# A change to a kernel

A Trainium2 kernel in raw Bass. Each change is traced through the code before it is run; then its result is given, and at the end why.

## The inputs

From the reference program:

~~~python
kernel_name = 'mk_decoder_postln_d1_seqx_r8_6a964c'
~~~

The reference program's inputs, by name, type and shape:

~~~text
x: float32 [4, 256, 256]
fside_BxS2xS2_0: float32 [4, 256, 256]
ctx_1024: float32 [4, 256, 128]
L0_attn_Lambda_unconstrained_re: float32 [32]
L0_attn_Lambda_im: float32 [32]
L0_attn_B_re: float32 [32, 256]
L0_attn_B_im: float32 [32, 256]
L0_attn_C_re: float32 [256, 32]
L0_attn_C_im: float32 [256, 32]
L0_attn_D: float32 [256]
L0_attn_log_Delta: float32 [64]
L0_ffn_gate_up_proj: float32 [8, 352, 256]
L0_ffn_down_proj: float32 [8, 256, 176]
L0_ffn_router_w: float32 [8, 256]
~~~

## The kernel

This version passes the check below. Parts that the changes do not touch are left out, as marked.

~~~python
from contextlib import ExitStack
import math
import concourse.bass as bass
from concourse import mybir
F32 = mybir.dt.float32
F32R = mybir.dt.float32r
BF16 = mybir.dt.bfloat16
I32 = mybir.dt.int32
U32 = mybir.dt.uint32
ALU = mybir.AluOpType
ACT = mybir.ActivationFunctionType
AX = mybir.AxisListType
P = 128
B = 4
S = 256
D = 256
TT = S // P
DC = D // P
# ... lines 19 to 21 left out
E = 8
H = 176
GU = 2 * H
# ... lines 25 to 27 left out
GUQ = GUW // 4
# ... lines 29 to 35 stand in the diff
NEG_BIAS = 0.01
# ... lines 37 to 44 left out
def decoder_block(nc, x, xT, wT, dwT, bT, c1, c2, params, d_rows, guT, dpT, out):
    with ExitStack() as ctx:
        def sb(name, shape, dt=F32):
            return ctx.enter_context(nc.sbuf_tensor(name, shape, dt))
        def sem(name):
            return ctx.enter_context(nc.semaphore(name))
        ps_gu = ctx.enter_context(nc.psum_tensor("ps_gu", [P, BANKS, 512], F32))
        ps_a = ctx.enter_context(nc.psum_tensor("ps_a", [P, 512], F32))
        ps_s = ctx.enter_context(nc.psum_tensor("ps_s", [P, 512], F32))
# ... lines 54 to 61 stand in the diff
        c1_raw, c2_raw = sb("c1_raw", [P, D]), sb("c2_raw", [P, D])
        cw1, cw2 = sb("cw1", [P, D]), sb("cw2", [P, D])
        d_raw, d_plus1 = sb("d_raw", [P, D]), sb("d_plus1", [P, D])
# ... lines 65 to 69 left out
        ident, ones = sb("ident", [P, P]), sb("ones", [P, P])
# ... lines 71 to 75 left out
        signs = sb("signs", [P, 3])
# ... lines 77 to 90 stand in the diff
        xs, ws = sb("xs", [P, DC, S]), sb("ws", [P, DC, 2 * I2])
        qmax, qsc, qinv = sb("qmax", [P, 4]), sb("qsc", [P, 4]), sb("qinv", [P, 4])
# ... lines 93 to 109 stand in the diff
        gap, half_tanh = sb("gap", [P, TT]), sb("half_tanh", [P, TT])
        one_hot = sb("one_hot", [P, 2, TT, E])
        both, apart = sb("both", [P, TT, E]), sb("apart", [P, TT, E])
        combine = sb("combine", [P, TT, E])
# ... lines 114 to 119 stand in the diff
        l_uf, l_ut, l_w, l_dw = (sem(n) for n in ("l_uf", "l_ut", "l_w", "l_dw"))
        consts_ready, cw_ready, gul_ready, gul2_ready, dph_ready, dpl_ready = (
            sem(n) for n in ("consts_ready", "cw_ready", "gul_ready", "gul2_ready", "dph_ready", "dpl_ready"))
        delta_ready, ln_ready, decay_log_ready, decay_ready, cycles_ready, trig_ready, table_ready = (
            sem(n) for n in ("delta_ready", "ln_ready", "decay_log_ready", "decay_ready", "cycles_ready",
                             "trig_ready", "table_ready"))
        dve_chain, act_chain, pool_chain = sem("dve_chain"), sem("act_chain"), sem("pool_chain")
        guh_ready = sem("guh_ready")
        (p_done, z_ready, zc_ready, zs_ready, y_done, ures_ready, var1_ready, rstd1_ready, x1_ready, x1T_done,
         w_max_done, ratio_ready, smooth_ready, xs_ready, ws_ready, xsT_done, wsT_done, qsx_ready, qsw_ready,
         xqr_ready, wqr_ready, xqT_done, wqT_done, xq_ready, wq_ready, h_done, rows_done, rows_ready,
# ... lines 131 to 165 stand in the diff
                sp.dma_start(w_feat[:], wT[b].rearrange("(c p) o -> p c o", p=P)).then_inc(l_w, 16)
            def load_down(b):
                if b > 0:
                    sp.wait_ge(as2_ready, b)
                sp.dma_start(dw_feat[:], dwT[b]).then_inc(l_dw, 16)
            def store(b, t):
                sp.wait_ge(y3_ready, b * TT + t + 1)
                sp.dma_start(out[b, t * P:(t + 1) * P], y3[:, t]).then_inc(stored[t], 16)
            sp.dma_start(par[:], params).then_inc(l_par, 16)
            load_tokens(0)
            sp.dma_start(c1_raw[:], c1).then_inc(l_c, 16)
            sp.dma_start(c2_raw[:], c2).then_inc(l_c, 16)
# ... lines 178 to 190 stand in the diff
                    load_gate_up(b + 2)
# ... lines 192 to 196 left out
            for t in range(TT):
                sp.wait_ge(stored[t], 16 * (B + 1))
        @block.tensor
        def _(pe):
# ... lines 201 to 204 left out
            def gate_up(b, k):
                t, e = divmod(k, E)
                if k == 0:
                    pe.wait_ge(x2hi_ready, b + 1)
                    pe.wait_ge(x2lo_ready, b + 1)
# ... lines 210 to 217 stand in the diff
                for c in range(DC):
                    tok, col = slice(t * P, (t + 1) * P), slice(lo + e * GU, E + (e + 1) * GU)
                    last = split_matmul(ps_gu[:, k % BANKS, lo:E + GU], x2_hi[:, c, tok], x2_lo[:, c, tok],
# ... lines 221 to 227 left out
            def hid_transpose(b, t, g):
# ... lines 229 to 243 stand in the diff
                    pe.wait_ge(moe_read, b * TT + t)
                for c in range(lo, hi):
                    last = split_matmul(ps_out[:, 0:D], hid_hi[:, c], hid_lo[:, c], dp_hi[:, c], dp_lo[:, c],
# ... lines 247 to 249 left out
            def transpose_to(dst, src, done):
                for i, block_ in enumerate(src):
                    last = pe.transpose(dst[:, i * P:(i + 1) * P], block_, ident[:])
                last.then_inc(done, 1)
            def blocks(a, rows, cols):
                return [a[:, r, c * P:(c + 1) * P] for c in range(cols) for r in range(rows)]
            def row_broadcast(dst, columns, done):
                for i in range(2):
                    last = pe.transpose(dst[:, i * P:(i + 1) * P], columns[:, i:i + 1].broadcast_to([P, P]), ident[:])
                last.then_inc(done, 1)
# ... lines 260 to 278 stand in the diff
                pe.wait_ge(ws_ready, b + 1)
                transpose_to(ps_a, blocks(ws, DC, 2), wsT_done)
            def quant_transpose(b):
                pe.wait_ge(xqr_ready, b + 1)
                transpose_to(ps_b, blocks(xq_r, TT, DC), xqT_done)
                pe.wait_ge(wqr_ready, b + 1)
                transpose_to(ps_a, blocks(wq_r, 2, DC), wqT_done)
            def expert_in(b):
# ... lines 287 to 294 left out
            def smooth2_transpose(b):
                pe.wait_ge(as2_ready, b + 1)
                transpose_to(ps_a, [as2[:, t * P:(t + 1) * P] for t in range(TT)], as2T_done)
                transpose_to(ps_b, [dws2[:, c * P:(c + 1) * P] for c in range(DC)], dws2T_done)
            def quant2_transpose(b):
                pe.wait_ge(aqr_ready, b + 1)
                transpose_to(ps_a, [aq_r[:, t] for t in range(TT)], aqT_done)
                pe.wait_ge(dqr_ready, b + 1)
                transpose_to(ps_b, [dq_r[:, c] for c in range(DC)], dqT_done)
            def expert_out(b):
                pe.wait_ge(aq_ready, b + 1)
                pe.wait_ge(dq_ready, b + 1)
                for t in range(TT):
                    last = pe.matmul(ps_a[:, t * D:(t + 1) * D], aq[:, t * P:(t + 1) * P], dq[:],
                                     start=True, stop=True)
                last.then_inc(out2_done, 1)
                row_broadcast(ps_b, qsc2[:, 2:4], rows2_done)
            def x2_transpose(b):
                pe.wait_ge(x2_ready, b + 1)
                transpose_to(ps_b, blocks(x2, TT, DC), x2T_done)
            def keep_busy(n):
                for _ in range(n):
                    pe.matmul(ps_gu[:, BANKS - 1, 0:P], ones[:], ones[:], start=True, stop=True)
            def body(m, b, s):
# ... lines 319 to 342 stand in the diff
                    if b is not None and k == 9:
                        quant2_transpose(b)
                    if m is not None and k == 10:
                        down(m, 0, 2)
                    if b is not None and k == 10:
                        expert_out(b)
                    if s is not None and k == 11:
# ... lines 350 to 361 stand in the diff
                if b is not None:
                    gate_up(b, 0)
# ... lines 364 to 368 left out
                if b is not None:
                    gate_up(b, 1)
                if m is not None:
                    down(m, 1, 2)
# ... lines 373 to 386 stand in the diff
            body(B - 1, None, None)
        @block.scalar
        def _(act):
            steps = [0]
            def then(ins):
                steps[0] += 1
                ins.then_inc(act_chain, 1)
                act.wait_ge(act_chain, steps[0])
            def silu(b, k):
                act.wait_ge(gu_done, b * SLOTS + k + 1)
                act.activation(sil[:, k % BANKS], ps_gu[:, k % BANKS, E:E + H], ACT.Silu).then_inc(sil_ready, 1)
            def hid_hi_copy(b, t, g):
                lo, hi = GROUPS[g]
# ... lines 400 to 405 stand in the diff
                    last = act.activation(xs[:, c], ps_s[:, c * S:(c + 1) * S], ACT.Copy,
# ... lines 407 to 413 left out
            def quant_x(b):
                act.wait_ge(qsx_ready, b + 1)
                for t in range(TT):
                    last = act.activation(xq_r[:, t], ps_b[:, t * D:(t + 1) * D], ACT.Identity,
                                          scale=qinv[:, t:t + 1], bias=round_bias[:])
                last.then_inc(xqr_ready, 1)
# ... lines 420 to 425 left out
            def unround_x(b):
                act.wait_ge(xqT_done, b + 1)
                act.activation(xq[:], ps_b[:].rearrange("p (c s) -> p c s", c=DC), ACT.Identity,
                               bias=unround_bias[:]).then_inc(xq_ready, 1)
# ... lines 430 to 433 left out
            def rows_copy(b):
                act.wait_ge(rows_done, b + 1)
# ... lines 436 to 442 stand in the diff
                    last = act.activation(aq_r[:, t], ps_a[:, t * I2:(t + 1) * I2], ACT.Identity,
                                          scale=qinv2[:, t:t + 1], bias=round_bias[:])
                last.then_inc(aqr_ready, 1)
            def unround2(b):
                act.wait_ge(aqT_done, b + 1)
                act.activation(aq[:], ps_a[:, 0:S], ACT.Identity, bias=unround_bias[:]).then_inc(aq_ready, 1)
                act.wait_ge(dqT_done, b + 1)
# ... lines 450 to 456 stand in the diff
                    act.wait_ge(gu_done, b * SLOTS)
                act.activation(x2_hi[:], ps_b[:].rearrange("p (c s) -> p c s", c=DC),
                               ACT.Copy).then_inc(x2hi_ready, 1)
# ... lines 460 to 464 left out
            def gap_tanh(b):
                act.wait_ge(gap_ready, b + 1)
                act.activation(half_tanh[:], gap[:], ACT.Tanh, scale=0.5).then_inc(tanh_ready, 1)
            def body(m, b, s):
# ... lines 469 to 516 left out
            act.activation(sv[:, 2:3], sv[:, 1:2], ACT.Ln, bias=1.0).then_inc(ln_ready, 1)
            act.wait_ge(cycles_ready, 1)
            act.activation(sin_t[:], cyc[:, 4], ACT.Sin, scale=TWO_PI)
# ... lines 520 to 536 stand in the diff
            x2_hi_copy(0)
# ... lines 538 to 549 left out
        def _(pool):
            steps = [0]
            def then(ins):
                steps[0] += 1
                ins.then_inc(pool_chain, 1)
                pool.wait_ge(pool_chain, steps[0])
            def restart():
                pool.sem_clear(pool_chain)
# ... lines 558 to 571 stand in the diff
                pool.tensor_tensor(rs[:, 1], rs[:, 0], minus_half[:], ALU.pow).then_inc(ready, 1)
            def smoothing(b):
                pool.wait_ge(ratio_ready, b + 1)
                pool.tensor_tensor(smooth[:, 1], ratio[:], half_pair[:, 1], ALU.pow).then_inc(inverse_ready, 1)
                pool.tensor_tensor(smooth[:, 0], ratio[:], half_pair[:, 0], ALU.pow).then_inc(smooth_ready, 1)
            def smoothing2(b):
# ... lines 578 to 589 stand in the diff
                    pool.wait_ge(moe_read, TT * b)
                pool.tensor_tensor(x2_res[:], x2[:], ones[:, 0:1].broadcast_to([P, TT, D]),
                                   ALU.mult).then_inc(x2res_ready, 1)
            def rstd_out(b, t):
                pool.wait_ge(var3_ready, b * TT + t + 1)
                column = [rs3[:, t, i:i + 1] for i in range(4)]
                pool.tensor_tensor(column[2], mv3[:, t, 0:1], minus_one[:], ALU.mult)
                then(pool.tensor_tensor(column[0], mv3[:, t, 1:2], ln_eps[:, 0:1], ALU.add))
# ... lines 598 to 619 stand in the diff
                    keep_x2(b)
# ... lines 621 to 644 left out
            pool.tensor_tensor(sv[:, 3:4], euler[:], par[:, 2:3], ALU.pow).then_inc(delta_ready, 1)
            pool.wait_ge(decay_log_ready, 1)
            pool.tensor_tensor(sv[:, 7:8], euler[:], sv[:, 6:7], ALU.pow).then_inc(decay_ready, 1)
            pool.wait_ge(l_d, 16)
            then(pool.tensor_scalar(d_plus1[:], d_raw[:], 1.0, 1.0, ALU.mult, ALU.add))
            pool.wait_ge(l_c, 32)
            pool.tensor_scalar(cw1[:], c1_raw[:], signs[:, 0:1], 1.0, ALU.mult, ALU.mult)
# ... lines 652 to 658 stand in the diff
                pool.wait_ge(guh_ready, q + 1)
# ... lines 660 to 677 stand in the diff
            restart()
            with pool.Fori(1, B - 1) as b:
                body(b - 1, b, b + 1)
# ... lines 681 to 684 left out
        def _(dve):
            steps = [0]
            def then(ins):
                steps[0] += 1
                ins.then_inc(dve_chain, 1)
                dve.wait_ge(dve_chain, steps[0])
# ... lines 691 to 693 left out
            def hidden(b, k):
                t, e = divmod(k, E)
                dve.wait_ge(sil_ready, b * SLOTS + k + 1)
                group = {0: 0, 2: 1, 5: 2}.get(e)
                if group is not None and t > 0:
                    dve.wait_ge(hidT_done, b * TT * NG + (t - 1) * NG + group + 1)
                dve.scalar_tensor_tensor(hid[:, e * H:(e + 1) * H], sil[:, k % BANKS], combine[:, t, e:e + 1],
                                         ps_gu[:, k % BANKS, E + H:E + GU], ALU.mult, ALU.mult).then_inc(hid_ready, 1)
            def hid_lo_sub(b, t, g):
# ... lines 703 to 709 stand in the diff
                ins = dve.tensor_tensor(s3[:, t], ps_out[:, 0:D], x2_res[:, t], ALU.add)
# ... lines 711 to 719 left out
            def weight_max(b):
                dve.wait_ge(l_w, 16 * (b + 1))
                then(dve.tensor_reduce(amax_w[:, 0:DC], w_feat[:], AX.X, ALU.max, apply_absolute_value=True))
                then(dve.tensor_scalar(amax_w[:, 0:DC], amax_w[:, 0:DC], Q_EPS, None, ALU.max))
                dve.reciprocal(rec_w[:, 0:DC], amax_w[:, 0:DC])
            def weight_max2(b):
                dve.wait_ge(l_dw, 16 * (b + 1))
                then(dve.tensor_reduce(amax_w[:, DC:DC + 1], dw_feat[:], AX.X, ALU.max, apply_absolute_value=True))
                then(dve.tensor_scalar(amax_w[:, DC:DC + 1], amax_w[:, DC:DC + 1], Q_EPS, None, ALU.max))
# ... lines 729 to 741 stand in the diff
                then(last)
                for t in range(TT):
                    last = dve.bn_aggr(mv[:, t], st[:, t])
                last.then_inc(ready, 1)
# ... lines 746 to 763 stand in the diff
                then(dve.tensor_reduce(amax_x[:], ps_s[:].rearrange("p (c s) -> p c s", c=DC), AX.X, ALU.max,
# ... lines 765 to 775 left out
            def gate_up_scale(b):
                dve.wait_ge(h_done, b + 1)
                dve.wait_ge(rows_ready, b + 1)
                dve.scalar_tensor_tensor(gate[:], ps_b[:, 0:S], qsc[:, 2:3], scale_rows[:], ALU.mult,
                                         ALU.mult).then_inc(gate_ready, 1)
                then(dve.scalar_tensor_tensor(up[:], ps_b[:, S:2 * S], qsc[:, 3:4], scale_rows[:], ALU.mult,
# ... lines 782 to 788 stand in the diff
            def smooth2_both(b):
                dve.wait_ge(inverse2_ready, b + 1)
                dve.tensor_scalar(as2[:], act2[:], smooth2[:, 1:2], None, ALU.mult)
                dve.wait_ge(smooth2_ready, b + 1)
                dve.tensor_scalar(dws2[:], dw_feat[:], smooth2[:, 0:1], None, ALU.mult).then_inc(as2_ready, 1)
            def quant_scales2(b):
# ... lines 795 to 801 left out
                dve.reciprocal(qinv2[:], qsc2[:]).then_inc(qsc2_ready, 1)
# ... lines 803 to 807 left out
            def expert_sum(b):
# ... lines 809 to 819 stand in the diff
# ... lines 820 to 827 left out
            def x2_lo_sub(b):
                dve.wait_ge(x2hi_ready, b + 1)
                dve.tensor_tensor(x2_lo[:], ps_b[:].rearrange("p (c s) -> p c s", c=DC), x2_hi[:],
                                  ALU.subtract).then_inc(x2lo_ready, 1)
            def route_top(b):
                dve.wait_ge(gu_done, b * SLOTS + 1)
# ... lines 834 to 838 left out
                dve.tensor_tensor(gap[:], top[:, :, 0], top[:, :, 1], ALU.subtract).then_inc(gap_ready, 1)
# ... lines 840 to 850 left out
            def route_shares(b):
                dve.wait_ge(tanh_ready, b + 1)
# ... lines 853 to 856 left out
            def body(m, b, s):
# ... lines 858 to 892 stand in the diff
# ... lines 893 to 918 left out
            def column(i):
                return sv[:, i:i + 1]
            def tables():
# ... lines 922 to 932 left out
                dve.tensor_scalar(column(6), column(5), delta, -1.0, ALU.mult, ALU.mult).then_inc(decay_log_ready, 1)
# ... lines 934 to 946 left out
                dve.tensor_tensor(cyc[:, 4], cyc[:, 3], cyc[:, 0], ALU.subtract).then_inc(cycles_ready, 1)
                then(dve.tensor_scalar(cyc[:, 2], cyc[:, 1], ROUND, ROUND, ALU.add, ALU.subtract))
                dve.tensor_tensor(cyc[:, 5], cyc[:, 1], cyc[:, 2], ALU.subtract).then_inc(cycles_ready, 1)
# ... lines 950 to 961 left out
                c_1, s_1 = cos_t[:, 1:2], sin_t[:, 1:2]
                dve.tensor_scalar(column(28), column(24), c_1, column(22), ALU.mult, ALU.add)
# ... lines 964 to 971 stand in the diff
                dve.tensor_tensor(gu_lo[:, :, cols], gu_raw[:, :, cols], gu_hi[:, :, cols],
                                  ALU.subtract).then_inc(gul_ready, 1)
            tables()
# ... lines 975 to 985 stand in the diff
# ... lines 986 to 988 left out
            for h in range(2):
# ... lines 990 to 1018 stand in the diff
            with dve.Fori(1, B - 1) as b:
                body(b - 1, b, b + 1)
# ... lines 1021 to 1023 left out
def kernel(x, fside_BxS2xS2_0, ctx_1024, L0_attn_Lambda_unconstrained_re, L0_attn_Lambda_im, L0_attn_B_re,
# ... lines 1025 to 1034 left out
    gate_up = np.asarray(L0_ffn_gate_up_proj).reshape(E * GU, D)
# ... lines 1036 to 1058 left out
~~~

## The check

Each version is built for the chip and then run in the instruction-level simulator with its race detector on. The run must end, and the outputs must be finite and agree with the reference within bounds. A version can fail by a data race, a semaphore race, a deadlock, NaN or inf, wrong values, a read of memory that it has not written, or a refusal by the build. The simulator fills memory that was never written with NaN and refuses most reads of bytes that still belong to an earlier tile. The race detector takes semaphore waits and drains, with what follows from them, as order. Queue order serves between TensorE's matmuls and transposes, except in the row-tile case below; on another engine it does not order a compute instruction's write after an earlier compute instruction's read, whatever the distance. It also counts as data races, when nothing orders them, two engines on one PSUM bank and 32-partition quadrant, reads included; two matmuls from different row tiles of one tiling mode into one bank and quadrant; and two Pool instructions in which different Q7 cores both read or both write the same 16 partitions, the cores being counted from each operand's start partition. A wait on an engine's compute instruction covers its earlier compute instructions. Most reads of SBUF or PSUM bytes last written under another tensor's name are refused, padding included.

## Change 1, to the kernel above

~~~diff
--- before.py
+++ after.py
@@ -29,7 +29,6 @@
 SLOTS = TT * E
 BANKS = 3
 GROUPS = [(0, 4), (4, 8), (8, HC)]
-BUSY = {2: 0, 4: 3, 8: 11, 9: 6, 10: 3, 11: 14, SLOTS: 0, SLOTS + 1: 4}
 EXPERTS_OF_GROUP = [-(-hi * P // H) for _, hi in GROUPS]
 LN_EPS = 1e-5
 SSM_EPS = 1e-4
@@ -54,8 +53,9 @@
         ps_b = ctx.enter_context(nc.psum_tensor("ps_b", [P, 512], F32))
         ps_tr = ctx.enter_context(nc.psum_tensor("ps_tr", [P, 512], F32))
         ps_out = ctx.enter_context(nc.psum_tensor("ps_out", [P, 512], F32))
-        u_tok = sb("u_tok", [P, TT, D])
-        u_feat = sb("u_feat", [P, DC, S])
+        ps_state = [ps_s, ps_out, ps_gu[:, 0], ps_gu[:, 1]]
+        tokens = sb("tokens", [P, B, TT, D])
+        u_feat = sb("u_feat", [P, B, DC, S])
         w_feat = sb("w_feat", [P, DC, 2 * I2])
         dw_feat = sb("dw_feat", [P, D])
         bt = sb("bt", [P, DC, P])
@@ -77,14 +77,13 @@
         euler = sb("euler", [P, 1])
         round_bias, unround_bias = sb("round_bias", [P, 1]), sb("unround_bias", [P, 1])
         sv = sb("sv", [P, 32])
-        cyc = sb("cyc", [P, 6, S])
+        scratch = sb("scratch", [P, 6 * S])
+        cyc = scratch[:].rearrange("p (i s) -> p i s", i=6)
         cos_t, sin_t = sb("cos_t", [P, S]), sb("sin_t", [P, S])
-        table_t, table = sb("table_t", [P, S]), sb("table", [P, S])
-        v_in, z = sb("v_in", [P, S]), sb("z", [P, S])
-        zc, zs = sb("zc", [P, S]), sb("zs", [P, S])
-        u_res = sb("u_res", [P, TT, D])
-        s1, x1 = sb("s1", [P, TT, D]), sb("x1", [P, TT, D])
-        st1, mv1, rs1 = sb("st1", [P, TT, 6]), sb("mv1", [P, TT, 2]), sb("rs1", [P, 2, TT])
+        table = sb("table", [P, S])
+        v_in, z = sb("v_in", [P, S]), sb("z", [P, B, S])
+        zc, zs = sb("zc", [P, B, S]), sb("zs", [P, B, S])
+        st1, mv1, rs1 = sb("st1", [P, B, TT, 6]), sb("mv1", [P, B, TT, 2]), sb("rs1", [P, B, 2, TT])
         amax_w, rec_w = sb("amax_w", [P, DC + 1]), sb("rec_w", [P, DC + 1])
         amax_x, ratio = sb("amax_x", [P, DC]), sb("ratio", [P, DC])
         smooth = sb("smooth", [P, 2, DC])
@@ -93,17 +92,17 @@
         xq_r, wq_r = sb("xq_r", [P, TT, D]), sb("wq_r", [P, 2, D])
         xq, wq = sb("xq", [P, DC, S], BF16), sb("wq", [P, DC, 2 * I2], BF16)
         scale_rows = sb("scale_rows", [P, S])
-        gate, up, sgate, act2 = (sb(n, [P, S]) for n in ("gate", "up", "sgate", "act2"))
+        gate, up, act2 = (sb(n, [P, S]) for n in ("gate", "up", "act2"))
         amax_a, ratio2 = sb("amax_a", [P, 1]), sb("ratio2", [P, 1])
         smooth2 = sb("smooth2", [P, 2])
         as2, dws2 = sb("as2", [P, S]), sb("dws2", [P, D])
         qmax2, qsc2, qinv2 = sb("qmax2", [P, 4]), sb("qsc2", [P, 4]), sb("qinv2", [P, 4])
         aq_r, dq_r = sb("aq_r", [P, TT, I2]), sb("dq_r", [P, DC, I2])
         aq, dq = sb("aq", [P, S], BF16), sb("dq", [P, D], BF16)
-        scale_rows2 = sb("scale_rows2", [P, D])
-        y2, s2, x2 = sb("y2", [P, TT, D]), sb("s2", [P, TT, D]), sb("x2", [P, TT, D])
+        s2, x2 = sb("s2", [P, TT, D]), sb("x2", [P, TT, D])
         st2, mv2, rs2 = sb("st2", [P, TT, 6]), sb("mv2", [P, TT, 2]), sb("rs2", [P, 2, TT])
         x2_hi, x2_lo = sb("x2_hi", [P, DC, S], F32R), sb("x2_lo", [P, DC, S], F32R)
+        x1_now = sb("x1_now", [P, TT, D])
         x1_res, x2_res = sb("x1_res", [P, TT, D]), sb("x2_res", [P, TT, D])
         logits, top = sb("logits", [P, TT, E]), sb("top", [P, TT, 8])
         top_at, top_no = sb("top_at", [P, TT, 8], U32), sb("top_no", [P, TT, 2])
@@ -114,6 +113,7 @@
         sil = sb("sil", [P, BANKS, H])
         hid = sb("hid", [P, EH])
         hid_hi, hid_lo = sb("hid_hi", [P, HC, P], F32R), sb("hid_lo", [P, HC, P], F32R)
+        hid_copy = scratch[:, 0:1024].rearrange("p (i n) -> p i n", i=2)
         s3, y3 = sb("s3", [P, TT, D]), sb("y3", [P, TT, D])
         st3, mv3, rs3 = sb("st3", [P, TT, 6]), sb("mv3", [P, TT, 2]), sb("rs3", [P, TT, 4])
         l_par, l_bt, l_c, l_d, l_gu, l_dp = (sem(n) for n in ("l_par", "l_bt", "l_c", "l_d", "l_gu", "l_dp"))
@@ -131,35 +131,50 @@
          gate_ready, sgate_ready, ratio2_ready, smooth2_ready, as2_ready, as2T_done, dws2T_done, qsc2_ready,
           aqr_ready, dqr_ready, aqT_done, dqT_done, aq_ready, dq_ready, out2_done, rows2_done,
          rows2_ready, var2_ready, rstd2_ready, x2_ready, x2T_done, x2hi_ready, x2lo_ready, x2res_ready,
-         sum1_ready, sum2_ready, x1res_ready, inverse_ready, inverse2_ready, gap_ready, tanh_ready) = (sem(n) for n in (
+         sum1_ready, sum2_ready, l_now, l_res, inverse_ready, inverse2_ready, gap_ready, tanh_ready) = (sem(n) for n in (
              "p_done z_ready zc_ready zs_ready y_done ures_ready var1_ready rstd1_ready x1_ready x1T_done "
              "w_max_done ratio_ready smooth_ready xs_ready ws_ready xsT_done wsT_done qsx_ready qsw_ready "
              "xqr_ready wqr_ready xqT_done wqT_done xq_ready wq_ready h_done rows_done rows_ready "
              "gate_ready sgate_ready ratio2_ready smooth2_ready as2_ready as2T_done dws2T_done qsc2_ready "
              "aqr_ready dqr_ready aqT_done dqT_done aq_ready dq_ready out2_done rows2_done "
              "rows2_ready var2_ready rstd2_ready x2_ready x2T_done x2hi_ready x2lo_ready x2res_ready "
-             "sum1_ready sum2_ready x1res_ready inverse_ready inverse2_ready gap_ready tanh_ready").split())
+             "sum1_ready sum2_ready l_now l_res inverse_ready inverse2_ready gap_ready tanh_ready").split())
         gu_done, sil_ready, hid_ready = sem("gu_done"), sem("sil_ready"), sem("hid_ready")
-        hidT_done, hid_hi_ready, hid_lo_ready = (
-            sem(n) for n in ("hidT_done", "hid_hi_ready", "hid_lo_ready"))
+        hidT_done, hid_hi_ready = sem("hidT_done"), sem("hid_hi_ready")
+        hid_copied, hid_lo_pool, hid_lo_dve = (sem(n) for n in ("hid_copied", "hid_lo_pool", "hid_lo_dve"))
         moe_done, moe_read, var3_ready, rstd3_ready, y3_ready = (
             sem(n) for n in ("moe_done", "moe_read", "var3_ready", "rstd3_ready", "y3_ready"))
         stored = [sem("stored0"), sem("stored1")]
         NG = len(GROUPS)
+        BY_POOL = [(0, 0), (0, 1), (1, 0)]
+        ALL = [(t, g) for t in range(TT) for g in range(NG)]
+        BY_DVE = [x for x in ALL if x not in BY_POOL]
+        def count_of(group, groups, b):
+            return b * len(groups) + groups.index(group) + 1
+        def wait_low_part(engine, b, group):
+            if group in BY_POOL:
+                engine.wait_ge(hid_lo_pool, count_of(group, BY_POOL, b))
+            else:
+                engine.wait_ge(hid_lo_dve, count_of(group, BY_DVE, b))
         def first(b):
             return isinstance(b, int) and b == 0
         block = ctx.enter_context(nc.Block())
         @block.sync
         def _(sp):
             def load_tokens(b):
-                if b > 0:
-                    sp.wait_ge(p_done, b)
-                sp.dma_start(u_feat[:], xT[b].rearrange("(c p) s -> p c s", p=P)).then_inc(l_uf, 16)
+                sp.dma_start(u_feat[:, b], xT[b].rearrange("(c p) s -> p c s", p=P)).then_inc(l_uf, 16)
                 if b == 0:
                     sp.dma_start(bt[:], bT.rearrange("(c p) m -> p c m", p=P)).then_inc(l_bt, 16)
+                sp.dma_start(tokens[:, b], x[b].rearrange("(t p) d -> p t d", p=P)).then_inc(l_ut, 16)
+            def bring_x1(b):
+                sp.wait_ge(x1_ready, b + 1)
+                sp.wait_ge(x1T_done, b)
+                sp.dma_start(x1_now[:], tokens[:, b]).then_inc(l_now, 16)
+            def bring_residual(b):
+                sp.wait_ge(x1_ready, b + 1)
                 if b > 0:
-                    sp.wait_ge(ures_ready, b)
-                sp.dma_start(u_tok[:], x[b].rearrange("(t p) d -> p t d", p=P)).then_inc(l_ut, 16)
+                    sp.wait_ge(sum2_ready, b)
+                sp.dma_start(x1_res[:], tokens[:, b]).then_inc(l_res, 16)
             def load_gate_up(b):
                 if b > 0:
                     sp.wait_ge(ws_ready, b)
@@ -178,13 +193,15 @@
             sp.dma_start(d_raw[:], d_rows).then_inc(l_d, 16)
             load_gate_up(0)
             load_down(0)
+            for b in range(1, B):
+                load_tokens(b)
             sp.dma_start(gu_raw[:], guT.rearrange("(c p) m -> p c m", p=P)).then_inc(l_gu, 16)
-            load_tokens(1)
             sp.dma_start(dp_raw[:], dpT.rearrange("(c p) m -> p c m", p=P)).then_inc(l_dp, 16)
             load_gate_up(1)
             for b in range(B):
-                if b + 2 < B:
-                    load_tokens(b + 2)
+                bring_residual(b)
+                if b > 0 and b + 1 < B:
+                    bring_x1(b + 1)
                 if b + 1 < B:
                     load_down(b + 1)
                 if b + 2 < B:
@@ -210,8 +227,9 @@
                     if first(b):
                         pe.wait_ge(gul_ready, 1)
                 if k == 1 and first(b):
-                    pe.wait_ge(gul_ready, 3)
-                    pe.wait_ge(gul2_ready, 1)
+                    pe.wait_ge(gul2_ready, 2)
+                if k == 6:
+                    pe.wait_ge(gul_ready, 2)
                 if k >= BANKS:
                     pe.wait_ge(hid_ready, b * SLOTS + k - BANKS + 1)
                 lo = 0 if k == 0 else E
@@ -229,15 +247,17 @@
                 lo, hi = GROUPS[g]
                 pe.wait_ge(hid_ready, b * SLOTS + t * E + EXPERTS_OF_GROUP[g])
                 n = t * NG + g
-                if n > 0:
-                    pe.wait_ge(hid_lo_ready, b * TT * NG + n)
+                if n > 0 and ALL[n - 1] in BY_POOL:
+                    pe.wait_ge(hid_copied, count_of(ALL[n - 1], BY_POOL, b))
+                elif n > 0:
+                    pe.wait_ge(hid_lo_dve, count_of(ALL[n - 1], BY_DVE, b))
                 for c in range(lo, hi):
                     last = pe.transpose(ps_tr[:, (c - lo) * P:(c - lo + 1) * P], hid[:, c * P:(c + 1) * P],
                                         ident[:])
                 last.then_inc(hidT_done, 1)
             def down(b, t, g):
                 lo, hi = GROUPS[g]
-                pe.wait_ge(hid_lo_ready, b * TT * NG + t * NG + g + 1)
+                wait_low_part(pe, b, (t, g))
                 if g == 0 and t == 0:
                     pe.wait_ge(dpl_ready, 1)
                 if g == 0 and t > 0:
@@ -260,19 +280,24 @@
             def state_in(b):
                 pe.wait_ge(l_uf, 16 * (b + 1))
                 for c in range(DC):
-                    last = pe.matmul(ps_s[:, 0:S], bt[:, c], u_feat[:, c], start=(c == 0), stop=(c == DC - 1))
+                    last = pe.matmul(ps_state[b][:, 0:S], bt[:, c], u_feat[:, b, c], start=(c == 0),
+                                     stop=(c == DC - 1))
                 last.then_inc(p_done, 1)
             def state_out(b):
                 pe.wait_ge(zc_ready, b + 1)
                 pe.wait_ge(zs_ready, b + 1)
                 for t in range(TT):
-                    pe.matmul(ps_s[:, t * D:(t + 1) * D], zc[:, t * P:(t + 1) * P], cw1[:], start=True, stop=False)
-                    last = pe.matmul(ps_s[:, t * D:(t + 1) * D], zs[:, t * P:(t + 1) * P], cw2[:],
-                                     start=False, stop=True)
+                    y, step = ps_state[b][:, t * D:(t + 1) * D], slice(t * P, (t + 1) * P)
+                    pe.matmul(y, zc[:, b, step], cw1[:], start=True, stop=False)
+                    last = pe.matmul(y, zs[:, b, step], cw2[:], start=False, stop=True)
                 last.then_inc(y_done, 1)
             def x1_transpose(b):
-                pe.wait_ge(x1_ready, b + 1)
-                transpose_to(ps_s, blocks(x1, TT, DC), x1T_done)
+                if isinstance(b, int) and b < 2:
+                    pe.wait_ge(x1_ready, b + 1)
+                    transpose_to(ps_s, blocks(tokens[:, b], TT, DC), x1T_done)
+                else:
+                    pe.wait_ge(l_now, 16 * (b - 1))
+                    transpose_to(ps_s, blocks(x1_now, TT, DC), x1T_done)
             def smooth_transpose(b):
                 pe.wait_ge(xs_ready, b + 1)
                 transpose_to(ps_b, blocks(xs, DC, TT), xsT_done)
@@ -319,24 +344,18 @@
                 for k in range(1, SLOTS):
                     if m is not None and k > 1:
                         gate_up(m, k)
-                    elif b is not None and k in BUSY:
-                        keep_busy(BUSY[k])
-                    if s is not None and k == 1:
-                        state_in(s)
                     if b is not None and k == 3:
                         quant_transpose(b)
                     if b is not None and k == 4:
                         expert_in(b)
                     if m is not None and k == 4:
                         hid_transpose(m, 0, 0)
-                    if s is not None and k == 5:
-                        state_out(s)
                     if m is not None and k == 7:
                         hid_transpose(m, 0, 1)
+                    if b is not None and k == 8:
+                        smooth2_transpose(b)
                     if m is not None and k == 8:
                         down(m, 0, 0)
-                    if b is not None and k == 8:
-                        smooth2_transpose(b)
                     if m is not None and k == 9:
                         hid_transpose(m, 0, 2)
                         down(m, 0, 1)
@@ -350,12 +369,8 @@
                         x1_transpose(s)
                     if m is not None and k == 11:
                         hid_transpose(m, 1, 0)
-                if b is not None and m is None:
-                    keep_busy(BUSY[SLOTS])
                 if b is not None:
                     x2_transpose(b)
-                if b is not None and m is None:
-                    keep_busy(BUSY[SLOTS + 1])
                 if m is not None:
                     hid_transpose(m, 1, 1)
                     down(m, 1, 0)
@@ -373,14 +388,33 @@
             pe.wait_ge(l_bt, 16)
             pe.wait_ge(consts_ready, 1)
             state_in(0)
-            keep_busy(27)
+            state_in(1)
+            keep_busy(20)
             pe.wait_ge(cw_ready, 1)
             state_out(0)
-            keep_busy(12)
+            state_in(2)
+            state_out(1)
+            state_in(3)
             x1_transpose(0)
-            keep_busy(9)
+            state_out(2)
             smooth_transpose(0)
-            body(None, 0, 1)
+            state_out(3)
+            quant_transpose(0)
+            keep_busy(3)
+            expert_in(0)
+            keep_busy(20)
+            smooth2_transpose(0)
+            keep_busy(6)
+            quant2_transpose(0)
+            keep_busy(3)
+            expert_out(0)
+            keep_busy(14)
+            x1_transpose(1)
+            x2_transpose(0)
+            keep_busy(4)
+            gate_up(0, 0)
+            smooth_transpose(1)
+            gate_up(0, 1)
             with pe.Fori(1, B - 1) as b:
                 body(b - 1, b, b + 1)
             body(B - 2, B - 1, None)
@@ -400,6 +434,9 @@
                 act.wait_ge(hidT_done, b * TT * NG + t * NG + g + 1)
                 act.activation(hid_hi[:, lo:hi], ps_tr[:, 0:(hi - lo) * P].rearrange("p (c m) -> p c m", m=P),
                                ACT.Copy).then_inc(hid_hi_ready, 1)
+                if (t, g) in BY_POOL:
+                    act.activation(hid_copy[:, g, 0:(hi - lo) * P], ps_tr[:, 0:(hi - lo) * P],
+                                   ACT.Copy).then_inc(hid_copied, 1)
             def smooth_x(b):
                 act.wait_ge(inverse_ready, b + 1)
                 for c in range(DC):
@@ -436,7 +473,7 @@
                 act.activation(scale_rows[:], ps_a[:, 0:S], ACT.Copy).then_inc(rows_ready, 1)
             def expert_silu(b):
                 act.wait_ge(gate_ready, b + 1)
-                act.activation(sgate[:], gate[:], ACT.Silu).then_inc(sgate_ready, 1)
+                act.activation(act2[:], gate[:], ACT.Silu).then_inc(sgate_ready, 1)
             def quant_a(b):
                 act.wait_ge(qsc2_ready, b + 1)
                 for t in range(TT):
@@ -450,7 +487,7 @@
                 act.activation(dq[:], ps_b[:, 0:D], ACT.Identity, bias=unround_bias[:]).then_inc(dq_ready, 1)
             def rows2_copy(b):
                 act.wait_ge(rows2_done, b + 1)
-                act.activation(scale_rows2[:], ps_b[:, 0:D], ACT.Copy).then_inc(rows2_ready, 1)
+                act.activation(scale_rows[:], ps_b[:, 0:D], ACT.Copy).then_inc(rows2_ready, 1)
             def x2_hi_copy(b):
                 act.wait_ge(x2T_done, b + 1)
                 if not first(b):
@@ -520,17 +557,21 @@
             act.wait_ge(cycles_ready, 2)
             act.activation(cos_t[:], cyc[:, 5], ACT.Sin, scale=TWO_PI).then_inc(trig_ready, 1)
             act.activation(half_tanh[:, 0:1], sv[:, 0:1], ACT.Silu)
-            act.wait_ge(l_gu, 16)
-            for q in range(4):
+            def gate_up_hi(q):
                 cols = slice(q * GUQ, (q + 1) * GUQ)
                 act.activation(gu_hi[:, :, cols], gu_raw[:, :, cols], ACT.Copy).then_inc(guh_ready, 1)
             smooth_x(0)
+            act.wait_ge(l_gu, 16)
+            gate_up_hi(0)
+            gate_up_hi(1)
+            quant_x(0)
+            gate_up_hi(2)
+            unround_x(0)
+            gate_up_hi(3)
+            rows_copy(0)
+            expert_silu(0)
             act.wait_ge(l_dp, 16)
             act.activation(dp_hi[:], dp_raw[:], ACT.Copy).then_inc(dph_ready, 1)
-            quant_x(0)
-            unround_x(0)
-            rows_copy(0)
-            expert_silu(0)
             quant_a(0)
             unround2(0)
             rows2_copy(0)
@@ -558,14 +599,14 @@
                 steps[0] = 0
             def residual(b):
                 pool.wait_ge(l_ut, 16 * (b + 1))
-                if not first(b):
-                    pool.wait_ge(var1_ready, b)
-                for t in range(TT):
-                    last = pool.tensor_tensor(u_res[:, t], u_tok[:, t], d_plus1[:], ALU.mult)
+                for t in range(TT):
+                    last = pool.tensor_tensor(tokens[:, b, t], tokens[:, b, t], d_plus1[:], ALU.mult)
                 last.then_inc(ures_ready, 1)
             def zs_product(b):
                 pool.wait_ge(z_ready, b + 1)
-                pool.tensor_tensor(zs[:], z[:], sin_t[:], ALU.mult).then_inc(zs_ready, 1)
+                pool.tensor_tensor(zs[:, b], z[:, b], sin_t[:], ALU.mult).then_inc(zs_ready, 1)
+            def rstd1(b):
+                rstd(b + 1, var1_ready, mv1[:, b], rs1[:, b], rstd1_ready)
             def rstd(n, var_ready, mv, rs, ready):
                 pool.wait_ge(var_ready, n)
                 then(pool.tensor_tensor(rs[:, 0], mv[:, :, 1], ln_eps[:], ALU.add))
@@ -578,12 +619,11 @@
                 pool.wait_ge(ratio2_ready, b + 1)
                 pool.tensor_tensor(smooth2[:, 1:2], ratio2[:], half_pair[:, 1, 0:1], ALU.pow).then_inc(inverse2_ready, 1)
                 pool.tensor_tensor(smooth2[:, 0:1], ratio2[:], half_pair[:, 0, 0:1], ALU.pow).then_inc(smooth2_ready, 1)
-            def keep_x1(b):
-                pool.wait_ge(x1_ready, b + 1)
-                if not first(b):
-                    pool.wait_ge(sum2_ready, b)
-                pool.tensor_tensor(x1_res[:], x1[:], ones[:, 0:1].broadcast_to([P, TT, D]),
-                                   ALU.mult).then_inc(x1res_ready, 1)
+            def hid_lo_sub(b, t, g):
+                lo, hi = GROUPS[g]
+                pool.wait_ge(hid_copied, count_of((t, g), BY_POOL, b))
+                pool.tensor_tensor(hid_lo[:, lo:hi], hid_copy[:, g, 0:(hi - lo) * P].rearrange("p (c m) -> p c m", m=P),
+                                   hid_hi[:, lo:hi], ALU.subtract).then_inc(hid_lo_pool, 1)
             def keep_x2(b):
                 pool.wait_ge(x2_ready, b + 1)
                 if not first(b):
@@ -598,22 +638,20 @@
                 then(pool.tensor_tensor(column[1], column[0], minus_half[:, 0:1], ALU.pow))
                 pool.tensor_tensor(column[3], column[1], column[2], ALU.mult).then_inc(rstd3_ready, 1)
             def body(m, b, s):
-                if s is not None:
-                    residual(s)
-                if s is not None:
-                    zs_product(s)
+                if m is not None:
+                    hid_lo_sub(m, 0, 0)
                 if b is not None:
                     smoothing2(b)
-                if s is not None:
-                    rstd(s + 1, var1_ready, mv1, rs1, rstd1_ready)
+                if m is not None:
+                    hid_lo_sub(m, 0, 1)
                 if m is not None:
                     rstd_out(m, 0)
                 if b is not None:
                     rstd(b + 1, var2_ready, mv2, rs2, rstd2_ready)
+                if m is not None:
+                    hid_lo_sub(m, 1, 0)
                 if s is not None:
                     smoothing(s)
-                if s is not None:
-                    keep_x1(s)
                 if m is not None:
                     rstd_out(m, 1)
                 if b is not None:
@@ -652,7 +690,10 @@
             pool.tensor_scalar(cw2[:], c2_raw[:], -2.0, 1.0, ALU.mult, ALU.mult).then_inc(cw_ready, 1)
             residual(0)
             zs_product(0)
-            rstd(1, var1_ready, mv1, rs1, rstd1_ready)
+            residual(1)
+            zs_product(1)
+            rstd1(0)
+            zs_product(2)
             def down_lo(lo, hi):
                 return pool.tensor_tensor(dp_lo[:, lo:hi], dp_raw[:, lo:hi], dp_hi[:, lo:hi], ALU.subtract)
             def gate_up_lo(q):
@@ -660,18 +701,20 @@
                 cols = slice(q * GUQ, (q + 1) * GUQ)
                 pool.tensor_tensor(gu_lo[:, :, cols], gu_raw[:, :, cols], gu_hi[:, :, cols],
                                    ALU.subtract).then_inc(gul2_ready, 1)
+            residual(2)
             smoothing(0)
-            keep_x1(0)
-            residual(1)
-            zs_product(1)
+            zs_product(3)
+            rstd1(1)
+            residual(3)
+            rstd1(2)
             gate_up_lo(2)
+            rstd1(3)
             smoothing2(0)
-            rstd(2, var1_ready, mv1, rs1, rstd1_ready)
+            gate_up_lo(1)
             pool.wait_ge(dph_ready, 1)
             down_lo(0, 3)
             rstd(1, var2_ready, mv2, rs2, rstd2_ready)
             smoothing(1)
-            keep_x1(1)
             down_lo(3, 8)
             down_lo(8, HC).then_inc(dpl_ready, 1)
             keep_x2(0)
@@ -703,7 +746,7 @@
                 lo, hi = GROUPS[g]
                 dve.wait_ge(hid_hi_ready, b * TT * NG + t * NG + g + 1)
                 dve.tensor_tensor(hid_lo[:, lo:hi], ps_tr[:, 0:(hi - lo) * P].rearrange("p (c m) -> p c m", m=P),
-                                  hid_hi[:, lo:hi], ALU.subtract).then_inc(hid_lo_ready, 1)
+                                  hid_hi[:, lo:hi], ALU.subtract).then_inc(hid_lo_dve, 1)
             def moe_sum(b, t):
                 dve.wait_ge(moe_done, b * TT + t + 1)
                 dve.wait_ge(x2res_ready, b + 1)
@@ -729,13 +772,11 @@
                 dve.reciprocal(rec_w[:, DC:DC + 1], amax_w[:, DC:DC + 1])
             def state_scan(b):
                 dve.wait_ge(p_done, b + 1)
-                then(dve.tensor_tensor(v_in[:], ps_s[:, 0:S], table[:], ALU.mult))
-                if not first(b):
-                    dve.wait_ge(zs_ready, b)
-                dve.tensor_tensor_scan(z[:], sv[:, 7:8].broadcast_to([P, S]), v_in[:], 0.0, ALU.mult,
+                then(dve.tensor_tensor(v_in[:], ps_state[b][:, 0:S], table[:], ALU.mult))
+                dve.tensor_tensor_scan(z[:, b], sv[:, 7:8].broadcast_to([P, S]), v_in[:], 0.0, ALU.mult,
                                        ALU.add).then_inc(z_ready, 1)
                 dve.wait_ge(z_ready, b + 1)
-                dve.tensor_tensor(zc[:], z[:], cos_t[:], ALU.mult).then_inc(zc_ready, 1)
+                dve.tensor_tensor(zc[:, b], z[:, b], cos_t[:], ALU.mult).then_inc(zc_ready, 1)
             def statistics(s, st, mv, ready):
                 for t in range(TT):
                     last = dve.bn_stats(st[:, t], s[:, t])
@@ -746,18 +787,17 @@
             def state_sum(b):
                 dve.wait_ge(y_done, b + 1)
                 dve.wait_ge(ures_ready, b + 1)
-                dve.tensor_tensor(s1[:], ps_s[:].rearrange("p (t d) -> p t d", t=TT), u_res[:],
-                                  ALU.add).then_inc(sum1_ready, 1)
+                dve.tensor_tensor(tokens[:, b], ps_state[b].rearrange("p (t d) -> p t d", t=TT)
+                                  if b > 1 else ps_state[b][:].rearrange("p (t d) -> p t d", t=TT),
+                                  tokens[:, b], ALU.add).then_inc(sum1_ready, 1)
             def state_statistics(b):
                 dve.wait_ge(sum1_ready, b + 1)
-                statistics(s1, st1, mv1, var1_ready)
+                statistics(tokens[:, b], st1[:, b], mv1[:, b], var1_ready)
             def x1_norm(b):
                 dve.wait_ge(rstd1_ready, b + 1)
-                if not first(b):
-                    dve.wait_ge(x1res_ready, b)
-                for t in range(TT):
-                    last = dve.tensor_scalar(x1[:, t], s1[:, t], mv1[:, t, 0:1], rs1[:, 1, t:t + 1],
-                                             ALU.subtract, ALU.mult)
+                for t in range(TT):
+                    last = dve.tensor_scalar(tokens[:, b, t], tokens[:, b, t], mv1[:, b, t, 0:1],
+                                             rs1[:, b, 1, t:t + 1], ALU.subtract, ALU.mult)
                 last.then_inc(x1_ready, 1)
             def smooth_ratio(b):
                 dve.wait_ge(x1T_done, b + 1)
@@ -782,7 +822,7 @@
                                               ALU.mult))
             def expert_act(b):
                 dve.wait_ge(sgate_ready, b + 1)
-                then(dve.tensor_tensor(act2[:], sgate[:], up[:], ALU.mult))
+                then(dve.tensor_tensor(act2[:], act2[:], up[:], ALU.mult))
                 then(dve.tensor_reduce(amax_a[:], act2[:], AX.X, ALU.max, apply_absolute_value=True))
                 then(dve.scalar_tensor_tensor(ratio2[:], amax_a[:], Q_EPS, rec_w[:, DC:DC + 1], ALU.max, ALU.mult))
                 dve.tensor_scalar(ratio2[:], ratio2[:], Q_EPS * Q_EPS, None, ALU.max).then_inc(ratio2_ready, 1)
@@ -809,11 +849,11 @@
                 dve.wait_ge(out2_done, b + 1)
                 dve.wait_ge(rows2_ready, b + 1)
                 for t in range(TT):
-                    last = dve.scalar_tensor_tensor(y2[:, t], ps_a[:, t * D:(t + 1) * D], qsc2[:, t:t + 1],
-                                                    scale_rows2[:], ALU.mult, ALU.mult)
+                    last = dve.scalar_tensor_tensor(s2[:, t], ps_a[:, t * D:(t + 1) * D], qsc2[:, t:t + 1],
+                                                    scale_rows[:], ALU.mult, ALU.mult)
                 then(last)
-                dve.wait_ge(x1res_ready, b + 1)
-                dve.tensor_tensor(s2[:], y2[:], x1_res[:], ALU.add).then_inc(sum2_ready, 1)
+                dve.wait_ge(l_res, 16 * (b + 1))
+                dve.tensor_tensor(s2[:], s2[:], x1_res[:], ALU.add).then_inc(sum2_ready, 1)
             def expert_statistics(b):
                 dve.wait_ge(sum2_ready, b + 1)
                 statistics(s2, st2, mv2, var2_ready)
@@ -858,35 +898,22 @@
                 for k in range(3, SLOTS):
                     if m is not None:
                         hidden(m, k - 1)
-                    if s is not None and k == 3:
-                        state_scan(s)
                     if b is not None and k == 5:
                         gate_up_scale(b)
-                    if m is not None and k == 5:
-                        hid_lo_sub(m, 0, 0)
                     if b is not None and k == 6:
                         expert_act(b)
-                    if s is not None and k == 6:
-                        state_sum(s)
                     if b is not None and k == 7:
                         smooth2_both(b)
-                    if s is not None and k == 7:
-                        state_statistics(s)
-                    if m is not None and k == 8:
-                        hid_lo_sub(m, 0, 1)
                     if b is not None and k == 8:
                         quant_scales2(b)
+                    if s is not None and k == 9:
+                        weight_max(s)
                     if m is not None and k == 9:
                         hid_lo_sub(m, 0, 2)
-                    if s is not None and k == 10:
-                        weight_max(s)
-                        x1_norm(s)
                     if m is not None and k == 11:
                         moe_sum(m, 0)
                     if b is not None and k == 11:
                         expert_sum(b)
-                    if m is not None and k == 12:
-                        hid_lo_sub(m, 1, 0)
                     if b is not None and k == 12:
                         expert_statistics(b)
                     if s is not None and k == 13:
@@ -964,8 +991,8 @@
                 then(dve.tensor_scalar(column(29), column(25), c_1, column(23), ALU.mult, ALU.subtract))
                 dve.scalar_tensor_tensor(column(30), column(25), s_1, column(28), ALU.mult, ALU.add)
                 then(dve.scalar_tensor_tensor(column(31), column(24), s_1, column(29), ALU.mult, ALU.subtract))
-                then(dve.tensor_scalar(table_t[:], cos_t[:], column(30), None, ALU.mult))
-                then(dve.scalar_tensor_tensor(table[:], sin_t[:], column(31), table_t[:], ALU.mult, ALU.add))
+                then(dve.tensor_scalar(v_in[:], cos_t[:], column(30), None, ALU.mult))
+                then(dve.scalar_tensor_tensor(table[:], sin_t[:], column(31), v_in[:], ALU.mult, ALU.add))
             def gate_up_lo(q):
                 dve.wait_ge(guh_ready, q + 1)
                 cols = slice(q * GUQ, (q + 1) * GUQ)
@@ -975,11 +1002,15 @@
             state_scan(0)
             weight_max(0)
             weight_max2(0)
+            state_scan(1)
             state_sum(0)
             state_statistics(0)
+            state_scan(2)
             x1_norm(0)
+            state_sum(1)
             smooth_ratio(0)
-            gate_up_lo(0)
+            state_statistics(1)
+            state_scan(3)
             dve.wait_ge(smooth_ready, 1)
             for c in range(DC):
                 last = dve.tensor_scalar(ws[:, c], w_feat[:, c], smooth[:, 0, c:c + 1], None, ALU.mult)
@@ -990,29 +1021,32 @@
                 last = dve.tensor_scalar(wq_r[:, h], ps_a[:, h * D:(h + 1) * D], qinv[:, 2 + h:3 + h], ROUND,
                                          ALU.mult, ALU.add)
             last.then_inc(wqr_ready, 1)
+            state_sum(2)
             dve.wait_ge(wqT_done, 1)
             dve.tensor_scalar(wq[:], ps_a[:].rearrange("p (c s) -> p c s", c=DC), -ROUND, None,
                               ALU.add).then_inc(wq_ready, 1)
+            state_statistics(2)
+            gate_up_scale(0)
+            state_sum(3)
+            expert_act(0)
+            x1_norm(1)
+            smooth2_both(0)
+            state_statistics(3)
+            quant_scales2(0)
+            x1_norm(2)
+            x1_norm(3)
             weight_max(1)
-            state_scan(1)
-            gate_up_lo(1)
-            gate_up_scale(0)
-            expert_act(0)
-            smooth2_both(0)
-            quant_scales2(0)
-            state_sum(1)
-            state_statistics(1)
             expert_sum(0)
             expert_statistics(0)
-            x1_norm(1)
             x2_norm(0)
+            gate_up_lo(0)
+            x2_lo_sub(0)
             smooth_ratio(1)
-            x2_lo_sub(0)
-            gate_up_lo(3)
             route_top(0)
             route_shares(0)
             hidden(0, 0)
             quant_scales(1)
+            gate_up_lo(3)
             hidden(0, 1)
             weight_max2(1)
             restart()
~~~

### Trace

1. Hunks in order.
 - Constants: `BUSY` is removed.
 - Buffers: `u_tok`, `u_res`, `s1` and `x1` merge into `tokens[P,B,TT,D]`. `u_feat`, `z`, `zc`, `zs`, `st1`, `mv1`, `rs1` gain a batch index. `ps_state` uses ps_s, ps_out and ps_gu banks 0 and 1. `cyc` and `hid_copy` share `scratch`. `sgate` becomes `act2`, `y2` becomes `s2`, `scale_rows2` becomes `scale_rows`, `table_t` becomes `v_in`. `x1_now` is new.
 - Semaphores: `x1res_ready` and `hid_lo_ready` go; `l_now`, `l_res`, `hid_copied`, `hid_lo_pool`, `hid_lo_dve` come.
 - SP: all token loads go up front, plus `bring_x1` and `bring_residual`.
 - PE: the gul waits change, `hid_transpose` and `down` use new counts, the state work moves into the prologue, and the prologue is unrolled.
 - ACT: `hid_copy` writes and a reordered prologue.
 - Pool: `hid_lo_sub`, `rstd1`, a changed body and a changed prologue.
 - DVE: state functions indexed by batch, a changed body and a changed prologue.

2. SP loads. `load_tokens(1..3)` now has no `p_done` or `ures_ready` wait. The destinations `u_feat[:, b]` and `tokens[:, b]` are disjoint, so bytes do not collide. The semaphores are still one `l_uf` and one `l_ut`. Can `pe.wait_ge(l_uf, 16)` be met by a mix of load 0 and load 1? The Trainium skill page on DMA says that two DMAs in flight on one semaphore can fill each other's count. Nothing printed orders load 1 after load 0 has landed, though lines 178 onwards put other transfers between them. This is a possible semaphore fault, dependent on timing or on how the detector regards one queue.

3. `bring_x1(2)` waits for `x1_ready` 3 and `x1T_done` 2. `x1_transpose(2)` waits for `l_now` 16*(2-1)=16. `bring_x1(3)` waits for `x1T_done` 3, after the previous read of `x1_now`, and the transpose waits for 32. `bring_residual(b)` waits for `sum2_ready` b, then `expert_sum(b)` waits for `l_res` 16*(b+1). Both counts close, with one transfer in flight on each.

4. State banks. `state_in(2)` writes ps_gu bank 0 and `keep_busy` writes bank 2, so they differ. `state_out(b)` overwrites the bank after `zc_ready` b+1, which follows the `v_in` read. Does `gate_up(0,0)` overwrite bank 0 before `state_sum(2)` reads it? It waits for `x2hi_ready` 1, which descends from `x2_norm(0)` on DVE, after `state_sum(2)` and `state_sum(3)`. That wait covers both banks.

5. Low-part counts. BY_POOL is (0,0),(0,1),(1,0) and BY_DVE is (0,2),(1,1),(1,2). For b=0, `hid_transpose(0,0,1)` waits for `hid_copied` 1; (0,0,2) waits for 2; (0,1,0) waits for `hid_lo_dve` 1; (0,1,1) waits for `hid_copied` 3. Each count matches three increments per batch. The copy lies at floats 0 to 1023 of `scratch`, whose 1536 floats suffice.

6. Prologue progress, first part. PE runs `state_in(0)`, `state_in(1)`, `state_out(0)`, `state_in(2)`, `state_out(1)`, `state_in(3)`, `x1_transpose(0)`. DVE runs `state_scan(0)`, `state_scan(1)`, `state_sum(0)`, `state_statistics(0)`, `state_scan(2)`, `x1_norm(0)`. Pool supplies `zs_product(0)`, `zs_product(1)`, then `rstd1(0)`. `p_done` 3 comes before `x1_norm(0)`, and `zs_ready` 2 comes before `state_out(1)`. `x1T_done` reaches 1 and `smooth_ratio(0)` runs.

7. Second part. Pool `smoothing(0)` gets `ratio_ready` 1 and signals. `zs_product(3)` waits for `z_ready` 4, from `state_scan(3)`, which DVE reaches without `smooth_ready`. `rstd1(1)` waits for `var1_ready` 2, from `state_statistics(1)`, before that scan. `rstd1(2)` waits for 3. DVE gives it in `state_statistics(2)`, after `wqT_done` 1, which PE reaches through `smooth_transpose(0)`, `state_out(3)` and `quant_transpose(0)`. `state_out(3)` needs `zs_ready` 4, already given. So Pool gets past `rstd1(2)` and on to `gate_up_lo(2)`. That waits for `guh_ready` 3, which ACT gives after `quant_x(0)`, so it passes.

8. Third part. The next Pool lines are `rstd1(3)` then `smoothing2(0)`. `rstd1(3)` calls `rstd(b + 1, var1_ready, ...)`, so Pool holds at `pool.wait_ge(var_ready, n)` with n=4. `statistics` increments `var1_ready` once per call. The calls are for batches 0, 1, 2 and 3, and the value is 3 after `state_statistics(2)`.

9. Can DVE reach `state_statistics(3)`? Its order is `gate_up_scale(0)`, `state_sum(3)`, `expert_act(0)`, `x1_norm(1)`, `smooth2_both(0)`, `state_statistics(3)`. `smooth2_both(0)` begins with `dve.wait_ge(inverse2_ready, b + 1)`, that is 1. The only printed increment of `inverse2_ready` is in Pool's `smoothing2`, whose first call is the line after `rstd1(3)`. Pool waits for DVE's fourth `var1_ready`, while DVE waits for Pool's first `inverse2_ready`.

10. Could another engine break the cycle? `var1_ready` is passed only from `state_statistics`, and the body no longer calls it. The queues run waits in program order, so neither engine can pass its wait. The cycle is independent of timing. PE then stops at `smooth2_transpose(0)` for `as2_ready` 1, and ACT at `quant_a(0)`.

11. Other places, briefly. `expert_silu` writes `act2` after `gate_ready`, and its old reader `smooth2_both` of the previous batch precedes that on DVE. `s2` in place is fenced by `then(last)`. `v_in` as table scratch is fenced by `then`.

12. Weighing. The shared `l_uf` and `l_ut` counts are a possible semaphore race. The cycle `rstd1(3)` – `smooth2_both(0)` holds on every schedule and stops the prologue. The forecast is a deadlock with Pool waiting for `var1_ready` 4 and DVE waiting for `inverse2_ready` 1.

Verdict before the run: it deadlocks (chance of passing: 3 in 100).

### Result

The version failed with a semaphore race.

~~~text
SemaphoreRace: PE (I-124) waits for semaphore $106 l_uf >= 32, which can be met by SP (I-61) (incremented it to 32) and also by SP (I-65) (incremented it to 64): on hardware the wait may pass after either.
~~~

## Trying a fix

Step 2 found it: `state_in(1)` waits for `l_uf` >= 32, which I-61, load 1, and I-65, load 3, can each complete. `l_ut` has the same slip. Each batch needs its own semaphore. Steps 8 and 9 name the deadlock behind it; `smoothing2(0)` must precede `rstd1(3)`.

~~~diff
--- before.py
+++ after.py
@@ -118,5 +118,7 @@
         st3, mv3, rs3 = sb("st3", [P, TT, 6]), sb("mv3", [P, TT, 2]), sb("rs3", [P, TT, 4])
         l_par, l_bt, l_c, l_d, l_gu, l_dp = (sem(n) for n in ("l_par", "l_bt", "l_c", "l_d", "l_gu", "l_dp"))
-        l_uf, l_ut, l_w, l_dw = (sem(n) for n in ("l_uf", "l_ut", "l_w", "l_dw"))
+        l_w, l_dw = sem("l_w"), sem("l_dw")
+        l_uf = [sem("l_uf%d" % i) for i in range(B)]
+        l_ut = [sem("l_ut%d" % i) for i in range(B)]
         consts_ready, cw_ready, gul_ready, gul2_ready, dph_ready, dpl_ready = (
             sem(n) for n in ("consts_ready", "cw_ready", "gul_ready", "gul2_ready", "dph_ready", "dpl_ready"))
@@ -163,8 +165,8 @@
         def _(sp):
             def load_tokens(b):
-                sp.dma_start(u_feat[:, b], xT[b].rearrange("(c p) s -> p c s", p=P)).then_inc(l_uf, 16)
+                sp.dma_start(u_feat[:, b], xT[b].rearrange("(c p) s -> p c s", p=P)).then_inc(l_uf[b], 16)
                 if b == 0:
                     sp.dma_start(bt[:], bT.rearrange("(c p) m -> p c m", p=P)).then_inc(l_bt, 16)
-                sp.dma_start(tokens[:, b], x[b].rearrange("(t p) d -> p t d", p=P)).then_inc(l_ut, 16)
+                sp.dma_start(tokens[:, b], x[b].rearrange("(t p) d -> p t d", p=P)).then_inc(l_ut[b], 16)
             def bring_x1(b):
                 sp.wait_ge(x1_ready, b + 1)
@@ -279,5 +281,5 @@
                 last.then_inc(done, 1)
             def state_in(b):
-                pe.wait_ge(l_uf, 16 * (b + 1))
+                pe.wait_ge(l_uf[b], 16)
                 for c in range(DC):
                     last = pe.matmul(ps_state[b][:, 0:S], bt[:, c], u_feat[:, b, c], start=(c == 0),
@@ -599,5 +601,5 @@
                 steps[0] = 0
             def residual(b):
-                pool.wait_ge(l_ut, 16 * (b + 1))
+                pool.wait_ge(l_ut[b], 16)
                 for t in range(TT):
                     last = pool.tensor_tensor(tokens[:, b, t], tokens[:, b, t], d_plus1[:], ALU.mult)
@@ -709,6 +711,6 @@
             rstd1(2)
             gate_up_lo(2)
+            smoothing2(0)
             rstd1(3)
-            smoothing2(0)
             gate_up_lo(1)
             pool.wait_ge(dph_ready, 1)
~~~

Each load wait now counts one transfer, and every printed caller passes a Python integer, so list indexing works. Six more semaphores should fit. On Pool, `smoothing2(0)` needs only `expert_act(0)`, which DVE runs before `smooth2_both(0)`; DVE then reaches `state_statistics(3)` and frees `rstd1(3)`. The remaining risk is a fault in the left-out lines or a write-after-read in the merged buffers, hidden until now. A pass is likelier than not. Chance of passing: 80 in 100.

The patched version passed the check.

The pass confirms that the version with both edits has no race or deadlock that the check finds; it was not run on a chip. One semaphore per batch cures the fault and keeps all the loads in flight, at the price of six more semaphores. `l_ut` is mended too. The swap of `smoothing2(0)` and `rstd1(3)` was not run alone, so that hunk's need rests on the trace, not on a run.

## Why change 1 failed

The deciding rule is on the Trainium skill's DMA page: up to 16 engines post their +1s independently, so two transfers in flight on one semaphore can fill each other's count. An increment that a wait did not count is safe when it is ordered after that wait or after the increments that it counted. Before the change `sp.wait_ge(p_done, b)` and `sp.wait_ge(ures_ready, b)` gave that order. Without them a matmul could read a `u_feat` slice that has not fully landed, so a chip would be harmed too.

The trace in hindsight. Step 2 found the fault, then left it as "a possible semaphore fault, dependent on timing or on how the detector regards one queue". The page it cited says that completion is not FIFO per issuing engine, and the printed lines put no wait between load 0 and load 1. Step 2 asked only about the wait for 16 with loads 0 and 1. The reported wait is the one for 32 in `state_in(1)`: it counts loads 0 and 1, and nothing printed orders loads 2 and 3 after that wait or after the increments that it counts, so the race there follows from the code.

Step 12 then ranked the cycle first. PE waits for `l_uf` 32 before the work that brings Pool to `rstd1(3)`, so the race is met earlier. The cycle of steps 8 to 10 does follow from the code, and the patched version lacks it, since `smoothing2(0)` now precedes `rstd1(3)`. No run shows the hang itself.

To carry over. When a change removes the waits between DMA loads that share one semaphore, recount every wait on it with all the loads in flight at once; a same-queue issue order does not make 16 * (b + 1) mean that load b has landed.
